# A change to a kernel

A Trainium2 kernel in raw Bass. Each change is traced through the code before it is run; then its result is given, and at the end why.

## The inputs

From the reference program:

~~~python
kernel_name = 'mk_flamingo_gated_d1_seqx_r8_21f7b5'
~~~

The reference program's inputs, by name, type and shape:

~~~text
x: float32 [64, 64, 256]
ctx_2048: float32 [64, 64, 256]
g_xattn: float32 [1]
g_ffn: float32 [1]
L0_xattn_Wq: float32 [256, 256]
L0_xattn_Wk: float32 [256, 256]
L0_xattn_Wv: float32 [256, 256]
L0_ffn_w_gate: float32 [1024, 256]
L0_ffn_w_up: float32 [1024, 256]
L0_ffn_w_down: float32 [256, 1024]
~~~

## The kernel

This version passes the check below.

~~~python
import concourse.bass as bass
from concourse import mybir
from contextlib import ExitStack
F32 = mybir.dt.float32
F32R = mybir.dt.float32r
F16 = mybir.dt.float16
BF16 = mybir.dt.bfloat16
I32 = mybir.dt.int32
ALU = mybir.AluOpType
ACT = mybir.ActivationFunctionType
AX = mybir.AxisListType
BATCH, SEQ, DIM = 64, 64, 256
HEADS, HD = 32, 8
HIDDEN = 1024
P = 128
PAIRS = BATCH * SEQ // P
GROUP = 4
GROUPS = PAIRS // GROUP
KD = DIM // P
CH = HIDDEN // P
GRP_T = 8
ROUNDS = 2
TPR = GRP_T // ROUNDS
VW = 2 * HD
KROW = 4 * HD
LN_EPS, RMS_EPS = 1e-5, 1e-6
RSQRT_BITS = float(0x5F3759DF - (1 << 22))
NEWTON = 3
SCALE = float(HD) ** -0.5
FFN_PIECES = [
    [("D", 0, 0), ("D", 0, 1), ("D", 1, 0), ("D", 1, 1), ("D", 2, 0), ("D", 2, 1)],
    [("D", 3, 0), ("D", 3, 1), ("G", 0), ("U", 0), ("G", 1), ("U", 1)],
    [("G", 2), ("U", 2), ("G", 3), ("U", 3), ("G", 4), ("U", 4)],
    [("G", 5), ("U", 5), ("G", 6), ("U", 6), ("G", 7), ("U", 7)],
]
FIRST_PIECES = [[], [(kind, c) for c in range(3) for kind in "GU"], [(kind, c) for c in range(3, 6) for kind in "GU"],
                [(kind, c) for c in range(6, CH) for kind in "GU"]]
class Step:
    def __init__(self, turn, half, q):
        self.turn, self.half, self.q = turn, half, q
        self.grp = turn * 2 + half
    def back(self, n):
        place = GROUP * self.half + self.q - n
        turns, place = divmod(place, 2 * GROUP)
        return Step(self.turn + turns, place // GROUP, place % GROUP)
    def exists(self):
        return 0 <= GROUP * self.grp + self.q < PAIRS
    def done(self, back=0, per=1):
        return self.grp * (GROUP * per) + per * (self.q - back + 1)
    def part(self, n, per):
        return self.grp * (GROUP * per) + (per * self.q + n)
    def group_count(self, per_group, back, extra=0):
        return self.grp * per_group + (extra - per_group * back)
    def pair(self):
        return GROUP * self.grp + self.q
    def ring(self, n):
        return (GROUP * self.half + self.q) % n
    def pieces(self):
        if self.grp == 1:
            return FIRST_PIECES[self.q] + [None] * (6 - len(FIRST_PIECES[self.q]))
        out = []
        for piece in FFN_PIECES[self.q]:
            back = 2 if piece[0] == "D" else 1
            ok = 0 <= self.grp - back < GROUPS
            out.append(piece if ok else None)
        return out
def slots(emit):
    for i in range(PAIRS + 2 * GROUP):
        group, q = divmod(i, GROUP)
        emit(Step(group // 2, group % 2, q))
def run(work, pair, *more):
    if pair.exists():
        work(pair, *more)
FIRST = Step(0, 0, 0)
def is_first(s):
    return (s.grp, s.q) == (0, 0)
FILL_PAIRS = 7
AHEAD = 2
def filling(s):
    return 0 <= GROUP * s.grp + s.q < FILL_PAIRS
def feeding(s):
    return GROUP * s.grp + s.q >= GROUP + 3
def wait(eng, sem, value):
    if not isinstance(value, int) or value > 0:
        eng.wait_ge(sem, value)
def flamingo_block(nc, x, ctx_in, g_attn, g_ffn, w_qkv, w_up, w_down, out):
    x_t = x.rearrange("(i t b) s d -> i t (b s) d", b=P // SEQ, t=2 * GROUP)
    c_t = ctx_in.rearrange("(i t b) s d -> i t (b s) d", b=P // SEQ, t=2 * GROUP)
    out_g = out.rearrange("(i g t b) s d -> i g (b s) t d", b=P // SEQ, t=GROUP, g=2)
    wqkv_d = w_qkv.rearrange("(k p) n -> p k n", p=P)
    wup_d = w_up.rearrange("(k p) n -> p k n", p=P)
    wdn_d = w_down.rearrange("(k p) n -> p k n", p=P)
    stack = ExitStack()
    with stack:
        def sb(name, shape, dt=F32):
            return stack.enter_context(nc.sbuf_tensor(name, shape, dt))
        def sem(name):
            return stack.enter_context(nc.semaphore(name))
        wqkv_hi, wqkv_lo = (sb(f"wqkv_{n}", [P, KD, 3 * DIM], F32R) for n in ("hi", "lo"))
        wup_hi, wup_lo = (sb(f"wup_{n}", [P, KD, 2 * HIDDEN], F32R) for n in ("hi", "lo"))
        wdn_hi, wdn_lo = (sb(f"wdn_{n}", [P, CH, DIM], F32R) for n in ("hi", "lo"))
        stage = sb("stage", [P, 2, 1024])
        ident32 = sb("ident32", [P, P])
        ident16 = sb("ident16", [P, P], F16)
        neg_half = sb("neg_half", [P, 1])
        one_and_half = sb("one_and_half", [P, 1])
        eps = sb("eps", [P, 1])
        gates = sb("gates", [P, 2])
        tgates = sb("tgates", [P, 2])
        ffn_gate = sb("ffn_gate", [P, 1])
        xbuf = sb("xbuf", [P, 8, DIM])
        cbuf = sb("cbuf", [P, 4, DIM])
        st1, mv1, ve1, rstd1 = sb("st1", [P, 6]), sb("mv1", [P, 2]), sb("ve1", [P, 1]), sb("rstd1", [P, 1])
        st2, mv2, ve2, rstd2 = sb("st2", [P, 6]), sb("mv2", [P, 2]), sb("ve2", [P, 1]), sb("rstd2", [P, 1])
        spare = sb("spare", [P, 2])
        xn = sb("xn", [P, 2, DIM])
        tT_hi, tT_lo = (sb(f"tT_{n}", [P, 2 * KD, P], F32R) for n in ("hi", "lo"))
        sq = sb("sq", [P, 2 * DIM])
        ss, half_ms, rqk, nt = (sb(n, [P, 2 * HEADS]) for n in ("ss", "half_ms", "rqk", "nt"))
        qk32 = sb("qk32", [P, 2 * DIM])
        q4 = sb("q4", [P, HEADS, 4, HD], F16)
        kz_flat = sb("kz", [P, GRP_T * 2 * 2 * 2 * KROW], F16)
        kz = kz_flat[:, :].rearrange("p (g a u z c d) -> p g a u z c d", a=2, u=2, z=2, c=4, d=HD)
        qT = sb("qT", [P, GRP_T, 2, SEQ], F16)
        kT = sb("kT", [P, 2, GRP_T, 2, SEQ], F16)
        vz_flat = sb("vz", [P, 2 * HEADS // 2 * 2 * 2 * VW])
        vz = vz_flat[:, :].rearrange("p (u t b a c) -> p u t b a c", u=2, b=2, a=2, c=VW)
        p32 = sb("p32", [P, ROUNDS, 2, 512])
        oT = sb("oT", [P, 512])
        asum = sb("asum", [P, DIM])
        rinv = sb("rinv", [P, HEADS])
        xr = sb("xr", [P, 8, DIM])
        yn = sb("yn", [P, 2, DIM])
        yT_hi, yT_lo = (sb(f"yT_{n}", [P, 2, KD, 512], F32R) for n in ("hi", "lo"))
        hb = sb("hb", [P, 3, 512])
        h_hi, h_lo = (sb(f"h_{n}", [P, CH, 512], F32R) for n in ("hi", "lo"))
        obuf = sb("obuf", [P, GROUP, DIM])
        bank = [stack.enter_context(nc.psum_tensor(f"bank{i}", [P, 512], F32)) for i in range(8)]
        ffn_ps = bank[0:3]
        tr_ps, qk_ps, o_ps = bank[3:6]
        s_ps = bank[6:8]
        def qk_bank(s):
            return ffn_ps[2] if filling(s) and s.q % 2 else qk_ps
        def v_ps(s):
            return (ffn_ps[0] if filling(s) else tr_ps)[:, 0:DIM]
        y_ps = s_ps[1][:, 0:DIM]
        def kz_rows(low, a):
            return kz[:, :, a, :, a, 2 * low:2 * low + 2, :]
        def k32(a):
            k = qk32[:, DIM:2 * DIM].rearrange("p (g u a d) -> p g u a d", u=2, a=2, d=HD)
            return k[:, :, :, a, :].unsqueeze(3).broadcast_to([P, GRP_T, 2, 2, HD])
        def ffn_bank(piece):
            kind, n = piece[0], piece[1]
            return ffn_ps[(n if kind == "D" else GROUP + 2 * n + (kind == "U")) % 3]
        names = """x_in0 x_in1 x_in2 x_in3 c_in0 c_in1 c_in2 c_in3 w_in0 w_in1 gate_in out_stored
            zeroed kz_zeroed ident_made const_made w_hi w_lo tanh_g gate_half
            bn1 mv1_done ve1_done rstd1_done xn_done tr_done tT_hi_done tT_lo_done qk_done v_done
            sq_done ss_done half_ms_done seeded newton nt1 nt2 nt3 norm_done hi_q hi_k lo_q lo_k qT_done kT_done
            v_taken s_done p_done pv_done oT_done o_done rinv_done attn_done x1_done bn2 mv2_done ve2_done rstd2_done yn_done
            y_tr yT_hi_done yT_lo_done up_done tanh_done gt_done h_done h_hi_done h_lo_done
            down_done out_ready""".split()
        S = {n: sem(n) for n in names}
        x_in = [S[f"x_in{i}"] for i in range(4)]
        c_in = [S[f"c_in{i}"] for i in range(4)]
        w_in = [S[f"w_in{i}"] for i in range(2)]
        pieces = [(wqkv_d[:, k, :], wqkv_hi[:, k, :], wqkv_lo[:, k, :]) for k in range(KD)]
        for k in range(KD):
            for u in range(2):
                c = slice(u * HIDDEN, (u + 1) * HIDDEN)
                pieces.append((wup_d[:, k, c], wup_hi[:, k, c], wup_lo[:, k, c]))
        for u in range(2):
            c = slice(4 * u, 4 * u + 4)
            flat = "p k n -> p (k n)"
            pieces.append((wdn_d[:, c, :], wdn_hi[:, c, :].rearrange(flat), wdn_lo[:, c, :].rearrange(flat)))
        QKV_PIECES, UP_PIECES = KD, 3 * KD
        def staged(i):
            return stage[:, i % 2, 0:pieces[i][1].shape[1]]
        def split_in_slot(s):
            i = QKV_PIECES + s.pair()
            return [i] if i < len(pieces) else []
        block = stack.enter_context(nc.Block())
        @block.sync
        def _(sp):
            def load_weights(i):
                if i >= 2:
                    sp.wait_ge(S["w_lo"], i - 1)
                dst = staged(i)
                if i >= UP_PIECES:
                    dst = dst.rearrange("p (k n) -> p k n", n=DIM)
                sp.dma_start(dst, pieces[i][0]).then_inc(w_in[i % 2], 16)
            def load_pair(s):
                pair = GROUP * s.half + s.q
                wait(sp, S["x1_done"], s.done(8))
                wait(sp, S["tr_done"], s.done(4))
                sp.dma_start(xbuf[:, s.ring(8), :], x_t[s.turn, pair, :, :]).then_inc(x_in[s.q], 16)
                sp.dma_start(cbuf[:, s.q, :], c_t[s.turn, pair, :, :]).then_inc(c_in[s.q], 16)
            def flip_q(s):
                wait(sp, S["s_done"], s.done(1, ROUNDS))
                sp.wait_ge(S["lo_q"], s.done())
                sp.dma_start(qT[:, :, :, :].rearrange("p g b n -> p g (b n)"), q4[:, :, :, :].rearrange("p h c d -> p (h c d)"),
                             transpose=True).then_inc(S["qT_done"], 16)
            def flip_k(s):
                sp.wait_ge(S["lo_k"], s.done())
                for b in range(2):
                    rows = slice(SEQ * b, SEQ * (b + 1))
                    sp.dma_start(kT[:, b, :, :, :].rearrange("p g a m -> p (g a) m"), kz_flat[rows, :],
                                 transpose=True).then_inc(S["kT_done"], 16)
            def emit(s):
                if s.pair() + AHEAD >= GROUP:
                    run(load_pair, s.back(-AHEAD))
                if QKV_PIECES <= s.pair() < len(pieces) - 2:
                    load_weights(s.pair() + 2)
                run(flip_q, s.back(2))
                run(flip_k, s.back(2))
            load_pair(Step(0, 0, 0))
            load_weights(0)
            load_weights(1)
            for q in range(1, GROUP):
                load_pair(Step(0, 0, q))
            for col, g in enumerate((g_attn, g_ffn)):
                sp.dma_start(gates[:, col:col + 1], g.partition_broadcast(P)).then_inc(S["gate_in"], 16)
            load_weights(2)
            load_weights(3)
            for i in range(PAIRS + 2):
                group, q = divmod(i, GROUP)
                emit(Step(group // 2, group % 2, q))
        @block.tensor
        def _(pe):
            mm = nc.tensor.matmul
            def product(o, left, right, first, last):
                (lh, ll), (rh, rl) = left, right
                mm(o, lh, rh, start=first, stop=False)
                mm(o, lh, rl, start=False, stop=False)
                return mm(o, ll, rh, start=False, stop=last)
            def transposes(s):
                pe.wait_ge(c_in[s.q], s.group_count(16, -1))
                if not filling(s.back(1)):
                    wait(pe, S["v_taken"], s.done(1))
                pe.wait_ge(S["xn_done"], s.done())
                for k in range(KD):
                    nc.tensor.transpose(tr_ps[:, k * P:(k + 1) * P], xn[:, s.ring(2), k * P:(k + 1) * P],
                                        ident32[:, :])
                for k in range(KD):
                    last = nc.tensor.transpose(tr_ps[:, (KD + k) * P:(KD + k + 1) * P],
                                               cbuf[:, s.q, k * P:(k + 1) * P], ident32[:, :])
                last.then_inc(S["tr_done"], 1)
            def project(s, part):
                if is_first(s):
                    pe.wait_ge(S["w_lo"], QKV_PIECES)
                pe.wait_ge(S["tT_hi_done"], s.done())
                pe.wait_ge(S["tT_lo_done"], s.done())
                def one(o, source, col):
                    for k in range(KD):
                        last = product(o, (tT_hi[:, KD * source + k, :], tT_lo[:, KD * source + k, :]),
                                       (wqkv_hi[:, k, col:col + DIM], wqkv_lo[:, k, col:col + DIM]),
                                       k == 0, k == KD - 1)
                    return last
                if part == "qk":
                    wait(pe, S["norm_done"], s.done(2 if filling(s) else 1))
                    one(qk_bank(s)[:, 0:DIM], 0, 0)
                    one(qk_bank(s)[:, DIM:2 * DIM], 1, DIM).then_inc(S["qk_done"], 1)
                else:
                    wait(pe, S["v_taken"], s.done(1))
                    one(v_ps(s), 1, 2 * DIM).then_inc(S["v_done"], 1)
            def scores(s, r):
                if r == 0:
                    pe.wait_ge(S["qT_done"], s.done(0, 16))
                    pe.wait_ge(S["kT_done"], s.done(0, 32))
                    wait(pe, S["p_done"], s.done(1, 2 * ROUNDS))
                    wait(pe, S["yT_lo_done"], s.done(2))
                else:
                    pe.wait_ge(S["p_done"], s.part(2, 2 * ROUNDS))
                for tt in range(TPR):
                    g = TPR * r + tt
                    for b in range(2):
                        for u in range(2):
                            rows = slice(SEQ * u, SEQ * (u + 1))
                            o = s_ps[u][:, :].rearrange("p (t b n) -> p t b n", t=TPR, b=2)
                            last = mm(o[:, tt, b, :], kT[rows, b, g, :, :].rearrange("p a m -> p (a m)"), qT[rows, g, b, :], start=True, stop=True)
                last.then_inc(S["s_done"], 1)
            def attend(s, r):
                if r == 0:
                    pe.wait_ge(S["v_taken"], s.done())
                    wait(pe, S["attn_done"], s.done(1))
                pe.wait_ge(S["p_done"], s.part(2 * r + 2, 2 * ROUNDS))
                for k in range(TPR // 2):
                    for b in range(2):
                        for j in range(4):
                            tt, u = 2 * k + j // 2, j % 2
                            t = 2 * (TPR * r + tt) + u
                            col = (TPR // 2 * r + k) * P + b * SEQ
                            last = mm(o_ps[32 * j:32 * j + 32, col:col + SEQ],
                                      vz[:, s.ring(2), t, b, :, :].rearrange("p a c -> p (a c)"),
                                      p32[:, r, u, tt * P + b * SEQ:tt * P + (b + 1) * SEQ], start=True, stop=True)
                last.then_inc(S["pv_done"], 1)
            def out_transposes(s):
                pe.wait_ge(S["oT_done"], s.done())
                for k in range(4):
                    cols = slice(k * P, (k + 1) * P)
                    last = nc.tensor.transpose(o_ps[:, cols], oT[:, cols], ident32[:, :])
                last.then_inc(S["o_done"], 1)
            def y_transposes(s):
                pe.wait_ge(S["yn_done"], s.done())
                pe.wait_ge(S["p_done"], s.done(-1, 2 * ROUNDS) if s.back(-1).exists() else 2 * ROUNDS * PAIRS)
                for k in range(KD):
                    last = nc.tensor.transpose(y_ps[:, k * P:(k + 1) * P], yn[:, s.ring(2), k * P:(k + 1) * P],
                                               ident32[:, :])
                last.then_inc(S["y_tr"], 1)
            def ffn_piece(s, i):
                piece = s.pieces()[i]
                if piece is None:
                    return
                if piece[0] == "D":
                    _, j, part = piece
                    if (j, part) == (0, 0):
                        pe.wait_ge(S["gt_done"], s.group_count(CH, 1))
                        if s.grp == 2:
                            pe.wait_ge(S["w_lo"], len(pieces))
                    if j >= 3 and part == 0:
                        pe.wait_ge(S["out_ready"], s.group_count(GROUP, 2, j - 2))
                    o = ffn_bank(piece)[:, 0:DIM]
                    tok = slice(j * P, (j + 1) * P)
                    for c in range(CH // 2 * part, CH // 2 * (part + 1)):
                        if j == 0:
                            pe.wait_ge(S["h_lo_done"], s.group_count(CH, 2, c + 1))
                        last = product(o, (h_hi[:, c, tok], h_lo[:, c, tok]), (wdn_hi[:, c, :], wdn_lo[:, c, :]),
                                       c == 0, c == CH - 1)
                    if part:
                        last.then_inc(S["down_done"], 1)
                    return
                up, c = piece[0] == "U", piece[1]
                if c == 0 and not up:
                    pe.wait_ge(S["yT_hi_done"], s.group_count(GROUP, 0))
                    pe.wait_ge(S["yT_lo_done"], s.group_count(GROUP, 0))
                    if s.grp == 1:
                        pe.wait_ge(S["w_lo"], UP_PIECES)
                n = 2 * c + up
                if s.grp == 1 and n == 1:
                    pe.wait_ge(S["norm_done"], FILL_PAIRS // 2 * 2)
                if s.grp == 1 and n == 2:
                    pe.wait_ge(S["v_taken"], FILL_PAIRS)
                if n < 3:
                    wait(pe, S["out_ready"], s.group_count(GROUP, 2, n + 2) if s.grp > 1 else 0)
                elif up:
                    pe.wait_ge(S["gt_done"], s.group_count(CH, 1, c))
                else:
                    pe.wait_ge(S["h_done"], s.group_count(CH, 1, c - 1))
                col = slice(up * HIDDEN + c * P, up * HIDDEN + (c + 1) * P)
                half = 1 - s.half
                for k in range(KD):
                    last = product(ffn_bank(piece)[:, :], (wup_hi[:, k, col], wup_lo[:, k, col]),
                                   (yT_hi[:, half, k, :], yT_lo[:, half, k, :]), k == 0, k == KD - 1)
                last.then_inc(S["up_done"], 1)
            pe.wait_ge(S["ident_made"], 2)
            def emit_filling(s):
                run(transposes, s)
                run(attend, s.back(3), 1)
                run(y_transposes, s.back(4))
                run(project, s, "qk")
                run(out_transposes, s.back(3))
                run(scores, s.back(2), 0)
                run(project, s, "v")
                run(scores, s.back(2), 1)
                run(attend, s.back(2), 0)
            def emit(s):
                if filling(s):
                    emit_filling(s)
                    return
                if not filling(s.back(1)):
                    run(project, s.back(1), "qk")
                run(attend, s.back(3), 1)
                run(y_transposes, s.back(4))
                if not filling(s.back(1)):
                    run(project, s.back(1), "v")
                ffn_piece(s.back(2), 0)
                run(out_transposes, s.back(3))
                run(transposes, s)
                run(scores, s.back(2), 0)
                ffn_piece(s.back(2), 1)
                ffn_piece(s.back(2), 2)
                run(scores, s.back(2), 1)
                run(attend, s.back(2), 0)
                ffn_piece(s.back(2), 3)
                ffn_piece(s.back(2), 4)
                ffn_piece(s.back(2), 5)
            slots(emit)
        @block.scalar
        def _(act):
            def split_weights(i):
                act.wait_ge(w_in[i % 2], 16 * (i // 2 + 1))
                nc.scalar.activation(pieces[i][1], staged(i), ACT.Copy).then_inc(S["w_hi"], 1)
            def split_more(s):
                for i in split_in_slot(s):
                    split_weights(i)
            def exps(s, r):
                act.wait_ge(S["s_done"], s.part(r + 1, ROUNDS))
                for u in range(2):
                    nc.scalar.activation(p32[:, r, u, :], s_ps[u][:, :], ACT.Exp, scale=SCALE).then_inc(S["p_done"], 1)
            def t_hi(s):
                act.wait_ge(S["tr_done"], s.done())
                nc.scalar.activation(tT_hi[:, :, :].rearrange("p k n -> p (k n)"), tr_ps[:, :],
                                     ACT.Copy).then_inc(S["tT_hi_done"], 1)
            def take_v(s):
                act.wait_ge(S["v_done"], s.done())
                wait(act, S["pv_done"], s.done(2, ROUNDS))
                for b in range(2):
                    heads = v_ps(s)[SEQ * b:SEQ * (b + 1), :].rearrange("p (t a d) -> p t a d", a=2, d=HD)
                    for a in range(2):
                        last = nc.scalar.activation(vz[SEQ * a:SEQ * (a + 1), s.ring(2), :, b, a, 0:HD], heads[:, :, a, :],
                                                    ACT.Copy)
                last.then_inc(S["v_taken"], 1)
            def squares(s):
                act.wait_ge(S["qk_done"], s.done())
                nc.scalar.activation(sq[:, :], qk_bank(s)[:, :], ACT.Square, scale=float(HD) ** -0.5).then_inc(S["sq_done"], 1)
            def y_hi(s):
                act.wait_ge(S["y_tr"], s.done())
                nc.scalar.activation(yT_hi[:, s.half, :, s.q * P:(s.q + 1) * P],
                                     y_ps.rearrange("p (k n) -> p k n", k=KD),
                                     ACT.Copy).then_inc(S["yT_hi_done"], 1)
            def k_high(s):
                act.wait_ge(S["norm_done"], s.done())
                wait(act, S["kT_done"], s.done(1, 32))
                for a in range(2):
                    last = nc.scalar.activation(kz_rows(0, a), k32(a), ACT.Copy)
                last.then_inc(S["hi_k"], 1)
            def take_oT(s):
                act.wait_ge(S["pv_done"], s.done(0, ROUNDS))
                nc.scalar.activation(oT[:, :], o_ps[:, :], ACT.Copy).then_inc(S["oT_done"], 1)
            def ffn_event(s, i):
                piece = s.pieces()[i]
                if piece is None or piece[0] == "D":
                    return
                c = piece[1]
                if piece[0] == "G":
                    act.wait_ge(S["up_done"], s.group_count(2 * CH, 1, 2 * c + 1))
                    wait(act, S["h_lo_done"], s.group_count(CH, 1, max(c - 2, 0)))
                    nc.scalar.activation(hb[:, c % 3, :], ffn_bank(piece)[:, :], ACT.Tanh,
                                         scale=0.5).then_inc(S["tanh_done"], 1)
                else:
                    act.wait_ge(S["h_done"], s.group_count(CH, 1, c + 1))
                    nc.scalar.activation(h_hi[:, c, :], hb[:, c % 3, :], ACT.Copy).then_inc(S["h_hi_done"], 1)
            def store_out(s):
                if s.grp >= 2:
                    if s.q == 1:
                        last = s.grp - 2 == GROUPS - 1
                        for j in range(GROUP) if last else (None,):
                            rows = slice(0, GROUP) if j is None else slice(j, j + 1)
                            act.wait_ge(S["out_ready"], s.group_count(GROUP, 2, rows.stop))
                            act.dma_start(out_g[s.turn - 1, s.half, :, rows, :],
                                          obuf[:, rows, :]).then_inc(S["out_stored"], 16)
                    elif s.q == 2:
                        act.wait_ge(S["out_stored"], s.group_count(16, 1))
            for i in range(QKV_PIECES):
                split_weights(i)
            def squash_gates():
                act.wait_ge(S["gate_in"], 32)
                nc.scalar.activation(tgates[:, :], gates[:, :], ACT.Tanh).then_inc(S["tanh_g"], 1)
            def emit_filling(s):
                if not is_first(s):
                    run(t_hi, s)
                run(take_oT, s.back(3))
                run(y_hi, s.back(4))
                run(take_v, s.back(1))
                run(squares, s)
                run(k_high, s.back(1))
                run(exps, s.back(2), 0)
                split_more(s)
                run(exps, s.back(2), 1)
            def emit(s):
                if filling(s):
                    emit_filling(s)
                    return
                if not filling(s.back(1)):
                    run(squares, s.back(1))
                run(take_oT, s.back(3))
                run(y_hi, s.back(4))
                run(take_v, s.back(1))
                ffn_event(s.back(2), 0)
                run(t_hi, s)
                run(exps, s.back(2), 0)
                ffn_event(s.back(2), 1)
                run(k_high, s.back(1))
                ffn_event(s.back(2), 2)
                store_out(s.back(2))
                run(exps, s.back(2), 1)
                ffn_event(s.back(2), 4)
                ffn_event(s.back(2), 3)
                ffn_event(s.back(2), 5)
            run(t_hi, FIRST)
            squash_gates()
            act.wait_ge(S["zeroed"], 2)
            act.wait_ge(S["kz_zeroed"], 1)
            slots(emit)
            act.wait_ge(S["out_stored"], 16 * (GROUPS - 1 + GROUP))
        @block.vector
        def _(dve):
            v = nc.vector
            v.memset(one_and_half[:, :], 1.5)
            v.memset(neg_half[:, :], -0.5).then_inc(S["const_made"], 1)
            v.memset(vz_flat[:, :], 0.0).then_inc(S["zeroed"], 1)
            def split_weights(i):
                dve.wait_ge(S["w_hi"], i + 1)
                v.tensor_tensor(pieces[i][2], staged(i), pieces[i][1].bitcast(F32), ALU.subtract).then_inc(S["w_lo"], 1)
            def split_more(s):
                for i in split_in_slot(s):
                    split_weights(i)
            def first_stats(s):
                dve.wait_ge(x_in[s.q], s.group_count(16, -1))
                v.bn_stats(st1[:, :], xbuf[:, s.ring(8), :]).then_inc(S["bn1"], 1)
            def first_mean(s):
                dve.wait_ge(S["bn1"], s.done())
                v.memset(spare[:, 0:1], 0.0)
                v.bn_aggr(mv1[:, :], st1[:, :]).then_inc(S["mv1_done"], 1)
            def first_norm(s):
                dve.wait_ge(S["rstd1_done"], s.done())
                v.tensor_scalar(xn[:, s.ring(2), :], xbuf[:, s.ring(8), :], mv1[:, 0:1], rstd1[:, 0:1],
                                ALU.subtract, ALU.mult).then_inc(S["xn_done"], 1)
            def t_lo(s):
                dve.wait_ge(S["tT_hi_done"], s.done())
                flat = "p k n -> p (k n)"
                v.tensor_tensor(tT_lo[:, :, :].rearrange(flat), tr_ps[:, :],
                                tT_hi[:, :, :].rearrange(flat).bitcast(F32), ALU.subtract).then_inc(S["tT_lo_done"], 1)
            def sums_of_squares(s):
                dve.wait_ge(S["sq_done"], s.done())
                v.tensor_reduce(ss[:, :], sq[:, :].rearrange("p (h d) -> p h d", d=HD), AX.X, ALU.add).then_inc(S["ss_done"], 1)
            def half_means(s):
                dve.wait_ge(S["ss_done"], s.done())
                v.tensor_scalar(half_ms[:, :], ss[:, :], RMS_EPS, 0.5, ALU.add, ALU.mult).then_inc(S["half_ms_done"], 1)
            def guess(s):
                dve.wait_ge(S["half_ms_done"], s.done())
                v.tensor_scalar(rqk[:, :].bitcast(I32), half_ms[:, :].bitcast(I32), -0.5, RSQRT_BITS,
                                ALU.mult, ALU.add).then_inc(S["seeded"], 1)
            def qk_norm(s):
                dve.wait_ge(S["newton"], s.done(0, NEWTON))
                wait(dve, S["lo_k"], s.done(1))
                v.tensor_tensor(qk32[:, :].rearrange("p (h d) -> p h d", d=HD),
                                qk_bank(s)[:, :].rearrange("p (h d) -> p h d", d=HD),
                                rqk[:, :].unsqueeze(2).broadcast_to([P, 2 * HEADS, HD]), ALU.mult).then_inc(S["norm_done"], 1)
            q32 = qk32[:, 0:DIM].rearrange("p (h d) -> p h d", d=HD).unsqueeze(2).broadcast_to([P, HEADS, 2, HD])
            def q_high(s):
                dve.wait_ge(S["norm_done"], s.done())
                wait(dve, S["qT_done"], s.done(1, 16))
                v.tensor_copy(q4[:, :, 0:4:2, :], q32).then_inc(S["hi_q"], 1)
            def q_low(s):
                dve.wait_ge(S["hi_q"], s.done())
                v.tensor_tensor(q4[:, :, 1:4:2, :], q32, q4[:, :, 0:4:2, :], ALU.subtract).then_inc(S["lo_q"], 1)
            def inverses(s):
                dve.wait_ge(S["o_done"], s.done())
                v.reciprocal(rinv[:, :], o_ps[:, :].rearrange("p (h c) -> p h c", c=VW)[:, :, HD]).then_inc(S["rinv_done"], 1)
            def normalize(s):
                dve.wait_ge(S["rinv_done"], s.done())
                v.tensor_tensor(asum[:, :].rearrange("p (h d) -> p h d", d=HD),
                                o_ps[:, :].rearrange("p (h c) -> p h c", c=VW)[:, :, 0:HD],
                                rinv[:, :].unsqueeze(2).broadcast_to([P, HEADS, HD]), ALU.mult).then_inc(S["attn_done"], 1)
            def residual(s):
                dve.wait_ge(S["attn_done"], s.done())
                v.scalar_tensor_tensor(out=xr[:, s.ring(8), :], in0=asum[:, :], scalar=tgates[:, 0:1], in1=xbuf[:, s.ring(8), :],
                                       op0=ALU.mult, op1=ALU.add).then_inc(S["x1_done"], 1)
            def second_stats(s):
                dve.wait_ge(S["x1_done"], s.done())
                v.bn_stats(st2[:, :], xr[:, s.ring(8), :]).then_inc(S["bn2"], 1)
            def second_mean(s):
                dve.wait_ge(S["bn2"], s.done())
                v.memset(spare[:, 1:2], 0.0)
                v.bn_aggr(mv2[:, :], st2[:, :]).then_inc(S["mv2_done"], 1)
            def second_norm(s):
                dve.wait_ge(S["rstd2_done"], s.done())
                v.tensor_scalar(yn[:, s.ring(2), :], xr[:, s.ring(8), :], mv2[:, 0:1], rstd2[:, 0:1],
                                ALU.subtract, ALU.mult).then_inc(S["yn_done"], 1)
            def y_lo(s):
                dve.wait_ge(S["yT_hi_done"], s.done())
                cols = slice(s.q * P, (s.q + 1) * P)
                v.tensor_tensor(yT_lo[:, s.half, :, cols], y_ps.rearrange("p (k n) -> p k n", k=KD),
                                yT_hi[:, s.half, :, cols].bitcast(F32), ALU.subtract).then_inc(S["yT_lo_done"], 1)
            def ffn_event(s, i):
                piece = s.pieces()[i]
                if piece is None:
                    return
                if piece[0] == "D":
                    _, j, part = piece
                    if part:
                        dve.wait_ge(S["down_done"], s.group_count(GROUP, 2, j + 1))
                        pair = GROUP * s.half + j
                        v.scalar_tensor_tensor(out=obuf[:, j, :], in0=ffn_bank(piece)[:, 0:DIM], scalar=ffn_gate[:, 0:1],
                                               in1=xr[:, pair, :], op0=ALU.mult, op1=ALU.add).then_inc(S["out_ready"], 1)
                    return
                c = piece[1]
                buf = hb[:, c % 3, :]
                if piece[0] == "G":
                    dve.wait_ge(S["tanh_done"], s.group_count(CH, 1, c + 1))
                    v.scalar_tensor_tensor(out=buf, in0=buf, scalar=1.0, in1=ffn_bank(piece)[:, :],
                                           op0=ALU.add, op1=ALU.mult).then_inc(S["gt_done"], 1)
                else:
                    dve.wait_ge(S["up_done"], s.group_count(2 * CH, 1, 2 * c + 2))
                    dve.wait_ge(S["gt_done"], s.group_count(CH, 1, c + 1))
                    v.tensor_tensor(buf, buf, ffn_bank(piece)[:, :], ALU.mult).then_inc(S["h_done"], 1)
            def ones_and_zeros():
                dve.wait_ge(S["zeroed"], 1)
                for a in range(2):
                    last = v.memset(vz[SEQ * a:SEQ * (a + 1), :, :, :, a, HD], 1.0)
                last.then_inc(S["zeroed"], 1)
                v.memset(kz_flat[:, :], 0.0).then_inc(S["kz_zeroed"], 1)
            def halve_gate():
                dve.wait_ge(S["tanh_g"], 1)
                v.tensor_scalar(ffn_gate[:, :], tgates[:, 1:2], 0.5, None, ALU.mult).then_inc(S["gate_half"], 1)
                dve.wait_ge(S["gate_half"], 1)
            def emit_filling(s):
                run(first_stats, s.back(-1))
                run(first_mean, s.back(-1))
                run(second_norm, s.back(4))
                if not is_first(s):
                    run(t_lo, s)
                run(y_lo, s.back(4))
                run(first_norm, s.back(-1))
                run(qk_norm, s.back(1))
                run(q_high, s.back(1))
                run(q_low, s.back(1))
                run(inverses, s.back(3))
                run(normalize, s.back(3))
                run(sums_of_squares, s)
                run(half_means, s)
                run(guess, s)
                run(residual, s.back(3))
                run(second_stats, s.back(3))
                run(second_mean, s.back(3))
                split_more(s)
            def emit(s):
                if filling(s):
                    emit_filling(s)
                    return
                if filling(s.back(1)):
                    run(second_norm, s.back(4))
                else:
                    run(first_stats, s)
                    run(first_mean, s)
                    run(sums_of_squares, s.back(1))
                    run(half_means, s.back(1))
                    run(guess, s.back(1))
                    run(first_norm, s)
                run(y_lo, s.back(4))
                ffn_event(s.back(2), 0)
                run(inverses, s.back(3))
                run(normalize, s.back(3))
                run(residual, s.back(3))
                run(t_lo, s)
                ffn_event(s.back(2), 1)
                if not feeding(s):
                    run(second_stats, s.back(3))
                    run(second_mean, s.back(3))
                run(qk_norm, s.back(1))
                run(q_high, s.back(1))
                run(q_low, s.back(1))
                if feeding(s):
                    run(second_stats, s.back(3))
                    run(second_mean, s.back(3))
                ffn_event(s.back(2), 2)
                ffn_event(s.back(2), 3)
                run(second_norm, s.back(3))
                ffn_event(s.back(2), 4)
                ffn_event(s.back(2), 5)
            run(first_stats, FIRST)
            run(first_mean, FIRST)
            run(first_norm, FIRST)
            ones_and_zeros()
            for i in range(QKV_PIECES):
                split_weights(i)
            run(t_lo, FIRST)
            halve_gate()
            slots(emit)
        @block.gpsimd
        def _(pool):
            g = nc.gpsimd
            g.memset(eps[:, :], LN_EPS)
            g.memset(ident32[:, :], 0.0).then_inc(S["const_made"], 1)
            g.memset(ident16[:, :], 0.0).then_inc(S["const_made"], 1)
            pool.wait_ge(S["const_made"], 3)
            for ident in (ident32, ident16):
                g.affine_select(out=ident[:, :], in_=ident[:, :], compare_op=ALU.not_equal, fill=1.0, base=0,
                                pattern=[[-1, P]], channel_multiplier=1).then_inc(S["ident_made"], 1)
            def variance(s, mv, ve, n):
                pool.wait_ge(S["mv" + n + "_done"], s.done())
                g.tensor_tensor(ve[:, :], mv[:, 1:2], eps[:, 0:1], ALU.add).then_inc(S["ve" + n + "_done"], 1)
            def rstd(s, ve, r, n):
                pool.wait_ge(S["ve" + n + "_done"], s.done())
                g.tensor_tensor(r[:, :], ve[:, :], neg_half[:, 0:1], ALU.pow).then_inc(S["rstd" + n + "_done"], 1)
            def newton(s, n):
                if n == 0:
                    pool.wait_ge(S["seeded"], s.done())
                else:
                    pool.wait_ge(S["newton"], s.part(n, NEWTON))
                g.tensor_tensor(nt[:, :], half_ms[:, :], rqk[:, :], ALU.mult).then_inc(S["nt1"], 1)
                pool.wait_ge(S["nt1"], s.part(n + 1, NEWTON))
                g.tensor_tensor(nt[:, :], nt[:, :], rqk[:, :], ALU.mult).then_inc(S["nt2"], 1)
                pool.wait_ge(S["nt2"], s.part(n + 1, NEWTON))
                g.tensor_tensor(nt[:, :], one_and_half[:, 0:1].broadcast_to([P, 2 * HEADS]), nt[:, :],
                                ALU.subtract).then_inc(S["nt3"], 1)
                pool.wait_ge(S["nt3"], s.part(n + 1, NEWTON))
                g.tensor_tensor(rqk[:, :], rqk[:, :], nt[:, :], ALU.mult).then_inc(S["newton"], 1)
            def k_low(s):
                pool.wait_ge(S["hi_k"], s.done())
                for a in range(2):
                    last = g.tensor_tensor(kz_rows(1, a), k32(a), kz_rows(0, a), ALU.subtract)
                last.then_inc(S["lo_k"], 1)
            def h_rest(s, i):
                piece = s.pieces()[i]
                if piece is None or piece[0] != "U":
                    return
                c = piece[1]
                pool.wait_ge(S["h_hi_done"], s.group_count(CH, 1, c + 1))
                g.tensor_tensor(h_lo[:, c, :], hb[:, c % 3, :], h_hi[:, c, :].bitcast(F32), ALU.subtract).then_inc(S["h_lo_done"], 1)
            def emit_filling(s):
                run(newton, s.back(1), 1)
                run(variance, s.back(-1), mv1, ve1, "1")
                run(rstd, s.back(-1), ve1, rstd1, "1")
                run(newton, s.back(1), 2)
                run(k_low, s.back(1))
                run(newton, s, 0)
                run(variance, s.back(3), mv2, ve2, "2")
                run(rstd, s.back(3), ve2, rstd2, "2")
            def emit(s):
                if filling(s):
                    emit_filling(s)
                    return
                if not filling(s.back(1)):
                    run(variance, s, mv1, ve1, "1")
                    run(rstd, s, ve1, rstd1, "1")
                    run(newton, s.back(1), 0)
                run(newton, s.back(1), 1)
                run(newton, s.back(1), 2)
                if feeding(s):
                    run(k_low, s.back(1))
                run(variance, s.back(3), mv2, ve2, "2")
                run(rstd, s.back(3), ve2, rstd2, "2")
                if not feeding(s):
                    run(k_low, s.back(1))
                h_rest(s.back(2), 1)
                h_rest(s.back(2), 3)
                h_rest(s.back(2), 5)
            run(variance, FIRST, mv1, ve1, "1")
            run(rstd, FIRST, ve1, rstd1, "1")
            slots(emit)
def kernel(x, ctx_2048, g_xattn, g_ffn, L0_xattn_Wq, L0_xattn_Wk, L0_xattn_Wv,
           L0_ffn_w_gate, L0_ffn_w_up, L0_ffn_w_down):
    import numpy as np
    import concourse.bacc as bacc
    from concourse.bass_utils import run_bass_kernel_spmd
    kv = np.concatenate([np.asarray(L0_xattn_Wk), np.asarray(L0_xattn_Wv)], axis=0)
    w_qkv = np.concatenate([np.asarray(L0_xattn_Wq), kv[0::2], kv[1::2]], axis=0).T
    w_up = np.concatenate([np.asarray(L0_ffn_w_gate), np.asarray(L0_ffn_w_up)], axis=0).T
    arrays = {
        "x": x, "ctx_in": ctx_2048, "g_attn": g_xattn, "g_ffn": g_ffn,
        "w_qkv": w_qkv, "w_up": w_up, "w_down": np.asarray(L0_ffn_w_down).T,
    }
    nc = bacc.Bacc("TRN2", target_bir_lowering=False, num_devices=1)
    args = []
    for name, a in arrays.items():
        a = arrays[name] = np.ascontiguousarray(a)
        args.append(nc.dram_tensor(name, a.shape, mybir.dt.from_np(a.dtype), kind="ExternalInput").ap())
    args.append(nc.dram_tensor("out", (BATCH, SEQ, DIM), F32, kind="ExternalOutput").ap())
    flamingo_block(nc, *args)
    r = run_bass_kernel_spmd(nc, [arrays], core_ids=[0])
    return r.results[0]["out"]
~~~

## The check

Each version is built for the chip and then run in the instruction-level simulator with its race detector on. The run must end, and the outputs must be finite and agree with the reference within bounds. A version can fail by a data race, a semaphore race, a deadlock, NaN or inf, wrong values, a read of memory that it has not written, or a refusal by the build. The simulator fills memory that was never written with NaN and refuses most reads of bytes that still belong to an earlier tile.

## Change 1, to the kernel above

~~~diff
--- before.py
+++ after.py
@@ -78,6 +78,16 @@
 AHEAD = 2
 def filling(s):
     return 0 <= GROUP * s.grp + s.q < FILL_PAIRS
+def lends_kz(s):
+    return filling(s) and s.q % 2 == 1
+def lends_qkT(s):
+    return filling(s) and s.q % 2 == 1 and s.pair() < FILL_PAIRS - 2
+def kz_before(s):
+    return 2 if filling(s) else 1
+def qkT_before(s):
+    return 1 if s.pair() > FILL_PAIRS - 2 else 2
+def landed(s, per):
+    return per * (s.pair() // 2 + 1)
 def feeding(s):
     return GROUP * s.grp + s.q >= GROUP + 3
 def wait(eng, sem, value):
@@ -119,10 +129,9 @@
         ss, half_ms, rqk, nt = (sb(n, [P, 2 * HEADS]) for n in ("ss", "half_ms", "rqk", "nt"))
         qk32 = sb("qk32", [P, 2 * DIM])
         q4 = sb("q4", [P, HEADS, 4, HD], F16)
-        kz_flat = sb("kz", [P, GRP_T * 2 * 2 * 2 * KROW], F16)
-        kz = kz_flat[:, :].rearrange("p (g a u z c d) -> p g a u z c d", a=2, u=2, z=2, c=4, d=HD)
-        qT = sb("qT", [P, GRP_T, 2, SEQ], F16)
-        kT = sb("kT", [P, 2, GRP_T, 2, SEQ], F16)
+        kz_own = sb("kz", [P, GRP_T * 2 * 2 * 2 * KROW], F16)
+        qT_own = sb("qT", [P, GRP_T * 2 * SEQ], F16)
+        kT_own = sb("kT", [P, 2 * GRP_T * 2 * SEQ], F16)
         vz_flat = sb("vz", [P, 2 * HEADS // 2 * 2 * 2 * VW])
         vz = vz_flat[:, :].rearrange("p (u t b a c) -> p u t b a c", u=2, b=2, a=2, c=VW)
         p32 = sb("p32", [P, ROUNDS, 2, 512])
@@ -135,6 +144,9 @@
         hb = sb("hb", [P, 3, 512])
         h_hi, h_lo = (sb(f"h_{n}", [P, CH, 512], F32R) for n in ("hi", "lo"))
         obuf = sb("obuf", [P, GROUP, DIM])
+        kz_lent = obuf[:, :, :].rearrange("p j n -> p (j n)").bitcast(F16)
+        lent = hb[:, :, :].rearrange("p j n -> p (j n)").bitcast(F16)
+        kT_lent, qT_lent = lent[:, 0:2 * GRP_T * 2 * SEQ], lent[:, 2 * GRP_T * 2 * SEQ:3 * GRP_T * 2 * SEQ]
         bank = [stack.enter_context(nc.psum_tensor(f"bank{i}", [P, 512], F32)) for i in range(8)]
         ffn_ps = bank[0:3]
         tr_ps, qk_ps, o_ps = bank[3:6]
@@ -144,8 +156,15 @@
         def v_ps(s):
             return (ffn_ps[0] if filling(s) else tr_ps)[:, 0:DIM]
         y_ps = s_ps[1][:, 0:DIM]
-        def kz_rows(low, a):
-            return kz[:, :, a, :, a, 2 * low:2 * low + 2, :]
+        def kz_of(s):
+            return kz_lent if lends_kz(s) else kz_own[:, :]
+        def qT_of(s):
+            return qT_lent if lends_qkT(s) else qT_own[:, :]
+        def kT_of(s):
+            return kT_lent if lends_qkT(s) else kT_own[:, :]
+        def kz_rows(s, low, a):
+            rows = kz_of(s).rearrange("p (g a u z c d) -> p g a u z c d", a=2, u=2, z=2, c=4, d=HD)
+            return rows[:, :, a, :, a, 2 * low:2 * low + 2, :]
         def k32(a):
             k = qk32[:, DIM:2 * DIM].rearrange("p (g u a d) -> p g u a d", u=2, a=2, d=HD)
             return k[:, :, :, a, :].unsqueeze(3).broadcast_to([P, GRP_T, 2, 2, HD])
@@ -155,7 +174,7 @@
         names = """x_in0 x_in1 x_in2 x_in3 c_in0 c_in1 c_in2 c_in3 w_in0 w_in1 gate_in out_stored
             zeroed kz_zeroed ident_made const_made w_hi w_lo tanh_g gate_half
             bn1 mv1_done ve1_done rstd1_done xn_done tr_done tT_hi_done tT_lo_done qk_done v_done
-            sq_done ss_done half_ms_done seeded newton nt1 nt2 nt3 norm_done hi_q hi_k lo_q lo_k qT_done kT_done
+            sq_done ss_done half_ms_done seeded newton nt1 nt2 nt3 norm_done hi_q hi_k lo_q lo_k qT_done0 qT_done1 kT_done0 kT_done1
             v_taken s_done p_done pv_done oT_done o_done rinv_done attn_done x1_done bn2 mv2_done ve2_done rstd2_done yn_done
             y_tr yT_hi_done yT_lo_done up_done tanh_done gt_done h_done h_hi_done h_lo_done
             down_done out_ready""".split()
@@ -163,6 +182,7 @@
         x_in = [S[f"x_in{i}"] for i in range(4)]
         c_in = [S[f"c_in{i}"] for i in range(4)]
         w_in = [S[f"w_in{i}"] for i in range(2)]
+        qT_done, kT_done = ([S[f"{n}T_done{i}"] for i in range(2)] for n in "qk")
         pieces = [(wqkv_d[:, k, :], wqkv_hi[:, k, :], wqkv_lo[:, k, :]) for k in range(KD)]
         for k in range(KD):
             for u in range(2):
@@ -195,16 +215,17 @@
                 sp.dma_start(xbuf[:, s.ring(8), :], x_t[s.turn, pair, :, :]).then_inc(x_in[s.q], 16)
                 sp.dma_start(cbuf[:, s.q, :], c_t[s.turn, pair, :, :]).then_inc(c_in[s.q], 16)
             def flip_q(s):
-                wait(sp, S["s_done"], s.done(1, ROUNDS))
+                wait(sp, S["s_done"], s.done(qkT_before(s), ROUNDS))
                 sp.wait_ge(S["lo_q"], s.done())
-                sp.dma_start(qT[:, :, :, :].rearrange("p g b n -> p g (b n)"), q4[:, :, :, :].rearrange("p h c d -> p (h c d)"),
-                             transpose=True).then_inc(S["qT_done"], 16)
+                sp.dma_start(qT_of(s).rearrange("p (g n) -> p g n", g=GRP_T), q4[:, :, :, :].rearrange("p h c d -> p (h c d)"),
+                             transpose=True).then_inc(qT_done[s.q % 2], 16)
             def flip_k(s):
                 sp.wait_ge(S["lo_k"], s.done())
                 for b in range(2):
                     rows = slice(SEQ * b, SEQ * (b + 1))
-                    sp.dma_start(kT[:, b, :, :, :].rearrange("p g a m -> p (g a) m"), kz_flat[rows, :],
-                                 transpose=True).then_inc(S["kT_done"], 16)
+                    half = kT_of(s).rearrange("p (b r m) -> p b r m", b=2, m=SEQ)[:, b, :, :]
+                    sp.dma_start(half, kz_of(s)[rows, :],
+                                 transpose=True).then_inc(kT_done[s.q % 2], 16)
             def emit(s):
                 if s.pair() + AHEAD >= GROUP:
                     run(load_pair, s.back(-AHEAD))
@@ -264,19 +285,21 @@
                     one(v_ps(s), 1, 2 * DIM).then_inc(S["v_done"], 1)
             def scores(s, r):
                 if r == 0:
-                    pe.wait_ge(S["qT_done"], s.done(0, 16))
-                    pe.wait_ge(S["kT_done"], s.done(0, 32))
+                    pe.wait_ge(qT_done[s.q % 2], landed(s, 16))
+                    pe.wait_ge(kT_done[s.q % 2], landed(s, 32))
                     wait(pe, S["p_done"], s.done(1, 2 * ROUNDS))
                     wait(pe, S["yT_lo_done"], s.done(2))
                 else:
                     pe.wait_ge(S["p_done"], s.part(2, 2 * ROUNDS))
+                qT = qT_of(s).rearrange("p (g b n) -> p g b n", g=GRP_T, b=2)
+                kT = kT_of(s).rearrange("p (b g n) -> p b g n", b=2, g=GRP_T)
                 for tt in range(TPR):
                     g = TPR * r + tt
                     for b in range(2):
                         for u in range(2):
                             rows = slice(SEQ * u, SEQ * (u + 1))
                             o = s_ps[u][:, :].rearrange("p (t b n) -> p t b n", t=TPR, b=2)
-                            last = mm(o[:, tt, b, :], kT[rows, b, g, :, :].rearrange("p a m -> p (a m)"), qT[rows, g, b, :], start=True, stop=True)
+                            last = mm(o[:, tt, b, :], kT[rows, b, g, :], qT[rows, g, b, :], start=True, stop=True)
                 last.then_inc(S["s_done"], 1)
             def attend(s, r):
                 if r == 0:
@@ -419,9 +442,9 @@
                                      ACT.Copy).then_inc(S["yT_hi_done"], 1)
             def k_high(s):
                 act.wait_ge(S["norm_done"], s.done())
-                wait(act, S["kT_done"], s.done(1, 32))
+                wait(act, kT_done[(s.q - kz_before(s)) % 2], landed(s.back(kz_before(s)), 32))
                 for a in range(2):
-                    last = nc.scalar.activation(kz_rows(0, a), k32(a), ACT.Copy)
+                    last = nc.scalar.activation(kz_rows(s, 0, a), k32(a), ACT.Copy)
                 last.then_inc(S["hi_k"], 1)
             def take_oT(s):
                 act.wait_ge(S["pv_done"], s.done(0, ROUNDS))
@@ -461,10 +484,10 @@
                 run(take_oT, s.back(3))
                 run(y_hi, s.back(4))
                 run(take_v, s.back(1))
+                split_more(s)
                 run(squares, s)
                 run(k_high, s.back(1))
                 run(exps, s.back(2), 0)
-                split_more(s)
                 run(exps, s.back(2), 1)
             def emit(s):
                 if filling(s):
@@ -489,7 +512,7 @@
             run(t_hi, FIRST)
             squash_gates()
             act.wait_ge(S["zeroed"], 2)
-            act.wait_ge(S["kz_zeroed"], 1)
+            act.wait_ge(S["kz_zeroed"], 2)
             slots(emit)
             act.wait_ge(S["out_stored"], 16 * (GROUPS - 1 + GROUP))
         @block.vector
@@ -539,7 +562,7 @@
             q32 = qk32[:, 0:DIM].rearrange("p (h d) -> p h d", d=HD).unsqueeze(2).broadcast_to([P, HEADS, 2, HD])
             def q_high(s):
                 dve.wait_ge(S["norm_done"], s.done())
-                wait(dve, S["qT_done"], s.done(1, 16))
+                wait(dve, qT_done[(s.q - 1) % 2], landed(s.back(1), 16))
                 v.tensor_copy(q4[:, :, 0:4:2, :], q32).then_inc(S["hi_q"], 1)
             def q_low(s):
                 dve.wait_ge(S["hi_q"], s.done())
@@ -599,7 +622,8 @@
                 for a in range(2):
                     last = v.memset(vz[SEQ * a:SEQ * (a + 1), :, :, :, a, HD], 1.0)
                 last.then_inc(S["zeroed"], 1)
-                v.memset(kz_flat[:, :], 0.0).then_inc(S["kz_zeroed"], 1)
+                v.memset(kz_own[:, :], 0.0).then_inc(S["kz_zeroed"], 1)
+                v.memset(kz_lent, 0.0).then_inc(S["kz_zeroed"], 1)
             def halve_gate():
                 dve.wait_ge(S["tanh_g"], 1)
                 v.tensor_scalar(ffn_gate[:, :], tgates[:, 1:2], 0.5, None, ALU.mult).then_inc(S["gate_half"], 1)
@@ -615,11 +639,11 @@
                 run(qk_norm, s.back(1))
                 run(q_high, s.back(1))
                 run(q_low, s.back(1))
-                run(inverses, s.back(3))
-                run(normalize, s.back(3))
                 run(sums_of_squares, s)
                 run(half_means, s)
                 run(guess, s)
+                run(inverses, s.back(3))
+                run(normalize, s.back(3))
                 run(residual, s.back(3))
                 run(second_stats, s.back(3))
                 run(second_mean, s.back(3))
@@ -699,7 +723,7 @@
             def k_low(s):
                 pool.wait_ge(S["hi_k"], s.done())
                 for a in range(2):
-                    last = g.tensor_tensor(kz_rows(1, a), k32(a), kz_rows(0, a), ALU.subtract)
+                    last = g.tensor_tensor(kz_rows(s, 1, a), k32(a), kz_rows(s, 0, a), ALU.subtract)
                 last.then_inc(S["lo_k"], 1)
             def h_rest(s, i):
                 piece = s.pieces()[i]
~~~

### Trace

1. Hunks in order.
- Five helpers are added: `lends_kz`, `lends_qkT`, `kz_before`, `qkT_before`, `landed`.
- `kz`, `qT`, `kT` become flat `*_own` tensors.
- `kz_lent` aliases `obuf`; `kT_lent` and `qT_lent` alias `hb`.
- Selectors `kz_of`, `qT_of`, `kT_of` and a step argument in `kz_rows` are added.
- `qT_done` and `kT_done` split into two semaphores each, by pair parity.
- `flip_q` waits with `qkT_before`; both flips pick buffer and semaphore per pair.
- `scores`, `k_high` and `q_high` wait on the parity semaphore with `landed`.
- In filling slots, the scalar `split_more` moves ahead of `squares`, and the vector `inverses`/`normalize` move behind `guess`.
- `kz_zeroed` now counts 2, with a second memset on `kz_lent`.
- `k_low` uses the per-step `kz_rows`.

2. Sizes and views. `kz_own` has 8*2*2*2*32 = 2048 halves. `obuf` holds 4*256*4 = 4096 bytes, also 2048 halves. `hb` holds 3*512*4 = 6144 bytes = 3072 halves; `kT_lent` takes 0..2047 and `qT_lent` 2048..3071. All fit exactly. The views keep partitions in dim 0, and the transposes still go from SBUF to SBUF in a 2-byte type, issued from one queue. No new SBUF is allocated.

3. Is `kz_lent` zeroed before use? `ones_and_zeros` memsets both copies, and the scalar engine waits `S["kz_zeroed"], 2` before `slots`. `k_high(1)` is later than that, and `k_low` follows through `hi_k`. The non-diagonal slots of the lent copy are therefore zeros.

4. `landed` arithmetic. Pair p is the (p//2+1)-th of its parity, so `landed(s,16)` for p=0,1,2,3 is 16,16,32,32. For `q_high(0)`, back(1) is pair -1: -1//2+1 = 0, no wait. For `k_high(0)` and `k_high(1)`, back(2) gives -2 and -1, both 0. Pair 31 gives 16*16 = 256, which is 16 transfers of odd parity. The counts are consistent.

5. `kz` reuse. Lent pairs are 1, 3, 5; own pairs are 0, 2, 4, 6, 7 and on. `kz_before` is 2 through pair 6: pair 6 waits for pair 4 (own) and pair 5 for pair 3 (lent). Pair 7 is not filling, so it waits for pair 6 through `kT_done[0]` at 32*4 = 128. Pair 8 waits for pair 7. Each waits for the transfer that last read its copy, so this holds.

6. `kT`/`qT` reuse, by hand. `lends_qkT` requires `s.pair() < FILL_PAIRS - 2`, that is p < 5, so lent pairs are 1 and 3. Own pairs are 0, 2, 4, 5, 6, 7 and on. The previous user of pair 2 is 0, of 3 is 1, of 4 is 2, of 5 is 4, of 6 is 5. `qkT_before` returns 1 only where `s.pair() > FILL_PAIRS - 2`, that is p > 5. Pair 5 gets 2, although its predecessor in the own copy is pair 4.
`flip_q(5)` waits `s_done` at `s.done(2, ROUNDS)` = 1*8 + 2*(1-2+1) = 8. Eight increments cover the scores of pairs 0..3 only; pair 4's rounds are increments 9 and 10. Pair 6 waits for 2*6 = 12, which is right.

7. Does another chain order `scores(4)` before `flip_q(5)`? The other wait is `lo_q` at 6, raised by `q_low(5)` in vector slot 6. Before it in that slot come:
- `second_norm(2)` and `first_norm(7)`, behind variance chains;
- `t_lo(6)`, behind `transposes(6)`;
- `y_lo(2)`, behind `y_transposes(2)`, which waits `p_done` at 16, pair 3's exponentials;
- `qk_norm(5)`, waiting `newton` at 18 and `lo_k` at 5;
- `q_high(5)`, waiting `qT_done[0]` at 48, only that pair 4 has landed.
On the PE, slot 6 runs `transposes(6)`, `attend(3,1)`, `y_transposes(2)`, `project(6,"qk")`, `out_transposes(3)`, and only then `scores(4,0)`, `project(6,"v")`, `scores(4,1)`. None of the vector waits reaches an `s_done` of 9 or 10.

8. The sync queue might help. Slot 7 first runs `load_pair(9)`, waiting `x1_done` at 2 and `tr_done` at 6; neither needs pair 4's scores. No weights load there, since 7 is past len(pieces)-2 = 6. Slot 6 issued `flip_q(4)` and `flip_k(4)`; `flip_k(4)` waits `lo_k` only. So `flip_q(5)` writes `qT_own` while `scores(4,0)` or `scores(4,1)` may be reading it.

9. `flip_k(5)` has no score wait of its own and leans on `flip_q` before it in the queue. Its wait is `lo_k` at 6: `k_low(5)` follows `hi_k(5)`, and scalar slot 6 places `k_high(5)` before `exps(4,0)`. So no link to `scores(4)` exists there either, and `kT_own` is equally exposed. For pairs 3 and 4 the wait of 2 is correct, which makes pair 5 the only bad trip.

10. Remaining loans. `hb` is first written by FFN `tanh` in slot 7 of the scalar queue, after `exps(3,1)` in slot 5 waited for `s_done` 8, so the lent reads are over. `obuf` is first written after `down_done` for group 2, behind `scores(5)`, which waited for `kT_done[1]`, so the lent `kz` reads are over.

11. Moved work. `split_more` in scalar slot 2 waits for weight piece 4, loaded at sync slot 2 behind `w_lo` 3, given by vector slot 0: no cycle. At slot 5, piece 7 sits behind flips of pair 2, needing `s_done` 2 and `lo_k` 3, both from earlier slots. `sums_of_squares(s)` needs `squares(s)`, which needs no `normalize(s.back(3))`; `guess` overwrites `rqk` after `qk_norm(s.back(1))` on the same engine. Nothing stalls.

12. Weighing. The run should get through the early pairs, then meet an unordered pair at pair 5: the transpose into `qT_own`/`kT_own` against pair 4's matmul reads. The missing order exists on every schedule, and the race detector is likely to report it before any wrong value is compared. The forecast is a data race.

Verdict before the run: it fails with a data race (chance of passing: 4 in 100).

### Result

The version failed with a data race.

~~~text
RaceCondition: Single-core race (core 0)
WRITE(qT) without proper synchronization with prior op READ(qT) which is PE instruction #427, but this WRITE is only synchronized with PE instructions through #410. The current op is SDMA packets on HWDGE queue of SP (qSPDynamicHW) engines 0,1,2,3,4,5,6,7,8,9,10,11,12,13,14,15 (#45 on engine 0).
Prior Instruction I-901 :  PE Matmult wait:S[yT_lo_done]>=3 out=[dt.float32@bank6_set:[[512, 128], [1, 64]]] in=[dt.float16@qT_set:[[1024, 64], [1, 64]], dt.float16@kT_set:[[2048, 64], [1, 128]]] start_tensor_calc=True stop_tensor_calc=True tile_size=(64, 128) tile_position=(0, 0) 
Current Instruction I-126 :  SP DmaTransposeAnt wait:S[lo_q]>=6 out=[dt.float16@qT_set:[[1024, 128], [128, 8], [1, 128]]] in=[dt.float16@q4_set:[[1024, 128], [1, 1024]]] tile_src_rows=16 tile_src_cols=128  update:S[qT_done1]+=16
~~~

## Trying a fix

Step 6 found it. lo_q>=6 and qT_done1 mark flip_q(5); PE #427, with yT_lo_done>=3, is in scores(4,0), past the synchronized #410. Pair 5 must wait one pair back, s_done at 10, which also guards kT through flip_k's queue position.

~~~diff
--- before.py
+++ after.py
@@ -86,5 +86,5 @@
     return 2 if filling(s) else 1
 def qkT_before(s):
-    return 1 if s.pair() > FILL_PAIRS - 2 else 2
+    return 1 if s.pair() >= FILL_PAIRS - 2 else 2
 def landed(s, per):
     return per * (s.pair() // 2 + 1)
~~~

Only pair 5 changes: s_done 10 covers both rounds of scores(4), before either transpose writes its own copy. Pairs 2, 3 and 4 still wait two back; pairs 6 onward already wait one. PE slot 6 raises count 10 without needing pair 5's flips in SP slot 7, so no cycle appears. Weight loads end before that slot. The parity counts and the first writes to hb and obuf remain ordered, leaving mainly the risk of a fault the race hid. Chance of passing: 91 in 100.

The patched version passed the check.

The run confirms that a wait of 10 removes the reported race and that no hidden fault shows in the simulator; the patched version was not run on a chip. The patch cures the fault and adds only needed order: pair 5's transposes give up the chance to overlap pair 4's scores, whose copy they share. Both loans stay. A condition written into `flip_q` could mend it too. The moved lines passed together, so none is proven alone.

## Why change 1 failed

A transpose may overwrite a copy only after the scores of the pair that last used that copy, so the distance waited back has to follow the buffer choice: one pair back wherever two neighbours share a copy. The passing kernel had a single copy and `s.done(1, ROUNDS)` for every pair, which gave pair 5 the same 10.

The rule comes from the code, the message and the Trainium skill's big-picture page: engines run in parallel, and unsynchronised access to the same memory is a real hazard. A chip could overwrite pair 4's operands during its scores (not run).

The trace in hindsight. The forecast was right, for the true cause. Step 6 decided it, by setting pair 5's predecessor, pair 4, against a wait of 8. Step 7 closed the escape: vector slot 6 reaches back only to `y_transposes(2)`, which agrees with the message.

Deciding steps 6 and 7 hold. Recounted: `newton` 18, `lo_k` 5, `qT_done[0]` 48, `p_done` 16, pair 6's wait 12, `x1_done` 2, `tr_done` 6.

Step 9's exposure of `kT_own` is the same fault, and the message does not name it; the patched version lacks it, because the wait of 10 precedes `flip_k(5)` in the queue. The passing run supports the closures in steps 5, 10 and 11 for the simulator.

To carry over. Where a change alternates between two buffers for only some iterations, list each iteration's buffer and its previous user, and compare the reuse wait with that list at the changeover, here `< FILL_PAIRS - 2` against `> FILL_PAIRS - 2`.
